# Two-layer Mamba, attention, ternary FFN and top-1 expert network

A Trainium2 kernel in Tile, and a series of changes to it. Each change is traced through the code, then its result is given.

`run` loads all weights and the four batch inputs in `setup`, then calls `mamba0`, `attention` with `bitffn`, `mamba1` and `experts` for each `b`, staggered over the batches, and `experts` stores the result. TensorE does the projections, convolutions, transposes and sums into eight PSUM banks (three `mm`, two `tp`, `y0`, `y1`, `o`), ScalarE does the activations and many copies out of PSUM, VectorE the scans and normalisations, and GpSimd some elementwise work in SBUF. The semaphores are generated from the order in which the Python code issues its reads and writes, so a stage sees `self.x[b]` and `self.h[b]` as the stages issued before it leave them. Tiles of one tag rotate through a fixed number of slots, each padded in SBUF to a multiple of 32 bytes per partition, and a slot passes on once all accessors of its earlier tile are done. The pools `const`, `tok`, `feat` and `scan` take 79648, 20480, 72736 and 36864 bytes per partition, and the Trainium skill's page "SBUF — State Buffer" puts the usable size at 208 KiB, which is 224 less 16 of descriptor scratch.

## The inputs

The reference program's inputs, by name, type and shape:

~~~text
L0_attn_x: float32 [4, 512, 128]
L0_attn_norm_m_w: float32 [128]
L0_attn_in_proj_w: float32 [512, 128]
L0_attn_conv_w: float32 [256, 1, 4]
L0_attn_conv_b: float32 [256]
L0_attn_x_proj_w: float32 [33, 256]
L0_attn_dt_w: float32 [256, 1]
L0_attn_dt_b: float32 [256]
L0_attn_A_log: float32 [256, 16]
L0_attn_D_skip: float32 [256]
L0_attn_out_proj_w: float32 [128, 256]
L0_attn_norm_attn_w: float32 [128]
L0_attn_q_w: float32 [128, 128]
L0_attn_k_w: float32 [64, 128]
L0_attn_v_w: float32 [64, 128]
L0_attn_o_w: float32 [128, 128]
L0_attn_norm_ffn_w: float32 [128]
L0_attn_gate_w: float32 [341, 128]
L0_attn_up_w: float32 [341, 128]
L0_attn_down_w: float32 [128, 341]
L0_ffn_W_fc: float32 [512, 128]
L0_ffn_ln_w: float32 [512]
L0_ffn_ln_b: float32 [512]
L0_ffn_W_proj: float32 [128, 512]
L1_attn_W_in: float32 [128, 512]
L1_attn_conv_w: float32 [4, 1, 256]
L1_attn_conv_b: float32 [256]
L1_attn_W_x: float32 [256, 96]
L1_attn_W_dt: float32 [64, 256]
L1_attn_b_dt: float32 [256]
L1_attn_A_log: float32 [256, 16]
L1_attn_D: float32 [256]
L1_attn_W_out: float32 [256, 128]
L1_ffn_router_w: float32 [128, 8]
L1_ffn_router_b: float32 [8]
L1_ffn_w1: float32 [8, 128, 1024]
L1_ffn_w2: float32 [8, 512, 128]
~~~

## The kernel

This version passes the check below.

~~~python
from contextlib import ExitStack
import concourse.bass as bass
import concourse.tile as tile
from concourse import mybir
from concourse._compat import with_exitstack
from concourse.masks import make_causal_mask, make_identity
F32 = mybir.dt.float32
I32 = mybir.dt.int32
AF = mybir.ActivationFunctionType
ALU = mybir.AluOpType
AX = mybir.AxisListType
PSUM = bass.MemoryType.PSUM
DRAM = bass.MemoryType.DRAM
P = 128
B, T, D = 4, 512, 128
NT = T // P
INNER, NB = 256, 2
NS, KC = 16, 4
DTR1 = 64
HEADS, HD = 4, 32
FFN = 341
FCH = [(0, 128), (128, 128), (256, 85)]
HID, NHC = 512, 4
E, EF = 8, 512
NG = 2
SCALE = HD ** -0.5
NEG = -1e30
_WIDTHS = [
    ("norm_m", 1), ("norm_a", 1), ("norm_f", 1),
    ("cw0", NB * KC), ("cb0", NB), ("db0", NB), ("al0", NB * NS), ("ds0", NB),
    ("lnw", NHC), ("lnb", NHC),
    ("cw1", NB * KC), ("cb1", NB), ("db1", NB), ("al1", NB * NS), ("ds1", NB),
]
COLS, _at = {}, 0
for _n, _w in _WIDTHS:
    COLS[_n] = (_at, _w)
    _at += _w
NV = _at
class Net:
    def __init__(self, ctx, tc, a, out):
        self.tc, self.nc, self.a, self.out = tc, tc.nc, a, out
        pool = lambda name, bufs, **k: ctx.enter_context(tc.tile_pool(name=name, bufs=bufs, **k))
        self.const = pool("const", 1)
        self.tok = pool("tok", 2)
        self.feat = pool("feat", 2)
        self.scan = pool("scan", 2)
        self.small = pool("small", 2)
        self.p_mm = pool("p_mm", 3, space=PSUM)
        self.p_tp = pool("p_tp", 2, space=PSUM)
        self.p_y = pool("p_y", 1, space=PSUM)
        self.p_o = pool("p_o", 1, space=PSUM)
        self.dram = pool("dram", 2, space=DRAM)
        self.x = [None] * B
    def c(self, name, shape, dtype=F32):
        return self.const.tile(shape, dtype, tag=name, name=name)
    def t4(self, name, bufs=None):
        return self.tok.tile([P, NT, D], F32, tag=name, name=name, bufs=bufs)
    def ft(self, name, shape, bufs=None, tag=None):
        return self.feat.tile(shape, F32, tag=tag or name, name=name, bufs=bufs)
    def big(self, name, shape):
        return self.ft(name, shape, tag="big")
    def mm(self, name):
        return self.p_mm.tile([P, T], F32, tag="mm", name=name)
    def mm4(self, name):
        return self.p_mm.tile([P, NT, D], F32, tag="mm", name=name)
    def sm(self, name, shape, bufs=None):
        return self.small.tile(shape, F32, tag=name, name=name, bufs=bufs)
    def vec(self, name):
        at, w = COLS[name]
        return self.vecs[:, at:at + w]
    def load(self, name, shape, view=None):
        t = self.c(f"w_{name}", shape)
        self.nc.sync.dma_start(out=t, in_=self.a[name] if view is None else view)
        return t
    def rows(self, name, chunks):
        w = self.a[name].shape[1]
        return self.load(name, [P, chunks, w], self.a[name].rearrange("(c p) n -> p c n", p=P))
    def setup(self):
        nc = self.nc
        self.load_x(0)
        self.vecs = self.load("vecs", [P, NV])
        self.win0 = self.load("in_proj_t", [D, 2 * INNER])
        self.wx0 = self.rows("x_proj_t", NB)
        self.dtw0 = self.load("dt_row", [1, INNER])
        self.ident = self.c("ident", [P, P])
        make_identity(nc, self.ident)
        self.causal = self.c("causal", [P, P])
        make_causal_mask(nc, self.causal, mask_val=NEG)
        self.nhalf = self.c("nhalf", [P, NT])
        nc.gpsimd.memset(self.nhalf, -0.5)
        self.ones = self.c("ones", [P, P])
        nc.gpsimd.memset(self.ones, 1.0)
        self.index = self.c("index", [P, NT, E])
        nc.gpsimd.iota(
            self.index, pattern=[[0, NT], [1, E]], base=-E, channel_multiplier=0,
            allow_small_or_imprecise_dtypes=True,
        )
        self.diag, self.neg_a = [], []
        for layer in range(2):
            cw = self.vec(f"cw{layer}")
            dg = self.c(f"diag{layer}", [P, NB * KC, P])
            for i in range(NB * KC):
                nc.vector.tensor_scalar(dg[:, i, :], self.ident, cw[:, i:i + 1], None, ALU.mult)
            self.diag.append(dg)
            ex = self.c(f"expa{layer}", [P, NB * NS])
            nc.scalar.activation(ex, self.vec(f"al{layer}"), AF.Exp)
            na = self.c(f"nega{layer}", [P, NB * NS])
            nc.vector.tensor_scalar(na, ex, -1.0, None, ALU.mult)
            self.neg_a.append(na)
        self.wout0 = self.rows("out_proj_t", NB)
        for b in range(1, B):
            self.load_x(b)
        self.wq = self.load("q_t", [D, D])
        self.wk = self.c("w_k_rep", [D, HEADS, HD])
        kt = self.a["k_t"]
        for h in range(HEADS):
            g = h // 2
            nc.sync.dma_start(out=self.wk[:, h, :], in_=kt[:, g * HD:(g + 1) * HD])
        self.wv = self.load("v_t", [D, 2 * HD])
        self.wo = self.load("o_t", [D, D])
        self.wg = self.load("gate_t", [D, FFN])
        self.wu = self.load("up_t", [D, FFN])
        self.wd = self.c("w_down", [P, len(FCH), D])
        for i, (f0, fn) in enumerate(FCH):
            nc.sync.dma_start(out=self.wd[:fn, i, :], in_=self.a["down_t"][f0:f0 + fn, :])
        raw = self.big("raw_fc", [D, HID])
        nc.sync.dma_start(out=raw, in_=self.a["fc_t"])
        self.wfc = self.ternary("fc", raw, [D, HID])
        raw = self.big("raw_pr", [P, NHC, D])
        nc.sync.dma_start(out=raw, in_=self.a["proj_t"].rearrange("(c p) n -> p c n", p=P))
        self.wpr = self.ternary("pr", raw, [P, NHC, D])
        self.win1 = self.load("win1", [D, 2 * INNER])
        self.wx1 = self.rows("wx1", NB)
        self.dtw1 = self.load("wdt1", [DTR1, INNER])
        self.wout1 = self.rows("wout1", NB)
        self.wr = self.load("router_w", [D, E])
        self.br = self.load("router_b", [P, E], self.a["router_b"].partition_broadcast(P))
        self.w1 = self.c("w1", [D, E, 2 * EF])
        self.w2 = self.c("w2", [P, E, EF // P, D])
        for e in range(E):
            nc.sync.dma_start(out=self.w1[:, e, :], in_=self.a["w1"][e])
            nc.sync.dma_start(out=self.w2[:, e, :, :], in_=self.a["w2"][e].rearrange("(c p) n -> p c n", p=P))
    def ternary(self, name, raw, shape):
        nc = self.nc
        col = self.c(f"abs_{name}", [P, 1])
        nc.vector.tensor_reduce(
            col, raw, AX.X if len(shape) == 2 else AX.XY, ALU.add, apply_absolute_value=True
        )
        ps = self.mm(f"abs_ps_{name}")
        nc.tensor.matmul(ps[:, 0:1], lhsT=self.ones, rhs=col, start=True, stop=True)
        thr = self.c(f"thr_{name}", [P, 1])
        nc.vector.tensor_scalar(thr, ps[:, 0:1], 0.5 / (D * HID), 0.5e-6, ALU.mult, ALU.add)
        nthr = self.c(f"nthr_{name}", [P, 1])
        nc.vector.tensor_scalar(nthr, thr, -1.0, None, ALU.mult)
        low = self.big(f"low_{name}", shape)
        nc.vector.tensor_scalar(low, raw, nthr, None, ALU.is_lt)
        w = self.c(f"tern_{name}", shape)
        nc.vector.scalar_tensor_tensor(w, raw, thr, low, ALU.is_gt, ALU.subtract)
        return w
    def load_x(self, b):
        self.x[b] = self.tok.tile([P, NT, D], F32, tag="x", name=f"x_{b}", bufs=B)
        self.nc.sync.dma_start(out=self.x[b], in_=self.a["x"][b].rearrange("(t p) d -> p t d", p=P))
    def rstd(self, name, var, eps):
        nc = self.nc
        ve = self.sm("ve", [P, NT], bufs=4)
        nc.gpsimd.tensor_scalar(ve, var, eps, None, ALU.add)
        r = self.sm("r", [P, NT], bufs=4)
        nc.gpsimd.tensor_tensor(r, ve, self.nhalf, ALU.pow)
        return r
    def moments(self, name, parts):
        nc = self.nc
        mv = self.sm("mv", [P, NT, 2], bufs=4)
        for t, part in enumerate(parts):
            st = self.sm("st", [P, 6], bufs=4)
            nc.vector.bn_stats(st, part)
            nc.vector.bn_aggr(mv[:, t, :], st)
        return mv
    def layernorm(self, name, x):
        nc = self.nc
        mv = self.moments(name, [x[:, t, :] for t in range(NT)])
        r = self.rstd(name, mv[:, :, 1], 1e-5)
        y = self.t4("h", bufs=3) if name == "in" else self.t4("ln")
        for t in range(NT):
            nc.vector.tensor_scalar(
                y[:, t, :], x[:, t, :], mv[:, t, 0:1], r[:, t:t + 1], ALU.subtract, ALU.mult
            )
        return y
    def rmsnorm(self, name, x):
        nc = self.nc
        ss = self.sm("ss", [P, NT], bufs=4)
        y = self.t4("ln")
        for t in range(NT):
            nc.scalar.activation(y[:, t, :], x[:, t, :], AF.Square, scale=D ** -0.5, accum_out=ss[:, t:t + 1])
        r = self.rstd(name, ss, 1e-6)
        for t in range(NT):
            nc.vector.tensor_scalar(y[:, t, :], x[:, t, :], r[:, t:t + 1], None, ALU.mult)
        return y
    def transposed(self, x, scale=None):
        nc = self.nc
        ps = self.p_tp.tile([P, T], F32, tag="tp", name="tp")
        for t in range(NT):
            nc.tensor.transpose(ps[:, t * P:(t + 1) * P], x[:, t, :], self.ident)
        y = self.ft("xT", [P, T])
        if scale is None:
            nc.scalar.copy(y, ps)
        else:
            nc.scalar.activation(y, ps, AF.Identity, scale=scale)
        return y
    def mamba(self, b, layer, xT):
        nc = self.nc
        win, wx, dtw, wout = (
            (self.win0, self.wx0, self.dtw0, self.wout0) if layer == 0
            else (self.win1, self.wx1, self.dtw1, self.wout1)
        )
        dtr = 1 if layer == 0 else DTR1
        cb, db, ds = (self.vec(f"{n}{layer}") for n in ("cb", "db", "ds"))
        diag, neg_a = self.diag[layer], self.neg_a[layer]
        xpad = self.ft("xpad", [P, NB, KC - 1 + T], bufs=1)
        nc.gpsimd.memset(xpad[:, :, 0:KC - 1], 0.0)
        sz = self.ft("sz", [P, NB, T], bufs=1)
        xs = self.ft("xs", [P, NB, T])
        for c in range(NB):
            ps = self.mm("in_ps")
            nc.tensor.matmul(ps, lhsT=win[:, c * P:(c + 1) * P], rhs=xT, start=True, stop=True)
            nc.scalar.copy(xpad[:, c, KC - 1:], ps)
        for c in range(NB):
            ps = self.mm("conv_ps")
            for k in range(KC):
                nc.tensor.matmul(
                    ps, lhsT=diag[:, c * KC + k, :], rhs=xpad[:, c, k:k + T],
                    start=(k == 0), stop=(k == KC - 1),
                )
            nc.scalar.activation(xs[:, c, :], ps, AF.Silu, bias=cb[:, c:c + 1])
        for c in range(NB):
            ps = self.mm("z_ps")
            nc.tensor.matmul(
                ps, lhsT=win[:, INNER + c * P:INNER + (c + 1) * P], rhs=xT, start=True, stop=True
            )
            nc.scalar.activation(sz[:, c, :], ps, AF.Silu)
        rows = dtr + 2 * NS
        ps = self.mm("x_ps")
        for c in range(NB):
            nc.tensor.matmul(
                ps[:rows, :], lhsT=wx[:, c, :], rhs=xs[:, c, :], start=(c == 0), stop=(c == NB - 1)
            )
        sp = self.ft("sp", [DTR1 + 2 * NS, T], bufs=1)
        nc.vector.tensor_copy(sp[:rows, :], ps[:rows, :])
        bcd = self.dram.tile([2, NS, T], F32, tag="bcd", name="bcd")
        nc.sync.dma_start(out=bcd.rearrange("w n t -> (w n) t"), in_=sp[dtr:rows, :])
        v = self.scan.tile([P, NB, T], F32, tag="dbu", name="sp_v", bufs=3)
        e = self.scan.tile([P, NB, T], F32, tag="da", name="sp_e")
        for c in range(NB):
            ps = self.mm("dl_ps")
            nc.tensor.matmul(
                ps, lhsT=dtw[:, c * P:(c + 1) * P], rhs=sp[:dtr, :], start=True, stop=True
            )
            nc.scalar.activation(v[:, c, :], ps, AF.Identity, bias=db[:, c:c + 1])
            nc.scalar.activation(e[:, c, :], ps, AF.Abs, bias=db[:, c:c + 1])
        nc.scalar.activation(e, e, AF.Exp, scale=-1.0)
        ln = self.scan.tile([P, NB, T], F32, tag="dbu", name="sp_l", bufs=3)
        nc.scalar.activation(ln, e, AF.Ln, bias=1.0)
        nc.vector.scalar_tensor_tensor(v, v, 0.0, e, ALU.max, ALU.add)
        nc.gpsimd.tensor_tensor(ln, ln, e, ALU.subtract)
        nc.vector.scalar_tensor_tensor(e, e, -0.5, e, ALU.mult, ALU.mult)
        nc.vector.scalar_tensor_tensor(ln, ln, 0.0, e, ALU.min, ALU.max)
        delta = self.ft("delta", [P, NB, T])
        nc.gpsimd.tensor_tensor(delta, v, ln, ALU.add)
        du = self.ft("du", [P, NB, T], bufs=1)
        nc.gpsimd.tensor_tensor(du, delta, xs, ALU.mult)
        y = [self.p_y.tile([P, T], F32, tag=f"y{c}", name=f"y{c}") for c in range(NB)]
        for n in range(NS):
            if n % NG == 0:
                rep = self.scan.tile([P, 2, NG, T], F32, tag="rep", name="rep")
                for w in range(2):
                    nc.sync.dma_start(
                        out=rep[:, w].rearrange("p n t -> p (n t)"),
                        in_=bcd[w, n:n + NG, :].rearrange("n t -> (n t)").partition_broadcast(P),
                    )
            da = self.scan.tile([P, NB, T], F32, tag="da", name="da")
            hs = self.scan.tile([P, NB, T], F32, tag="dbu", name="hs", bufs=3)
            for c in range(NB):
                nc.scalar.activation(
                    da[:, c, :], delta[:, c, :], AF.Exp, scale=neg_a[:, c * NS + n:c * NS + n + 1]
                )
            b_n = rep[:, 0, n % NG, :].unsqueeze(1).to_broadcast([P, NB, T])
            c_n = rep[:, 1, n % NG, :].unsqueeze(1).to_broadcast([P, NB, T])
            nc.vector.tensor_tensor(hs, du, b_n, ALU.mult)
            for c in range(NB):
                nc.vector.tensor_tensor_scan(
                    hs[:, c, :], da[:, c, :], hs[:, c, :], 0.0, ALU.mult, ALU.add
                )
            nc.gpsimd.tensor_tensor(hs, hs, c_n, ALU.mult)
            for c in range(NB):
                nc.tensor.matmul(
                    y[c], lhsT=self.ident, rhs=hs[:, c, :], start=(n == 0), stop=(n == NS - 1)
                )
        for c in range(NB):
            nc.vector.scalar_tensor_tensor(
                xs[:, c, :], xs[:, c, :], ds[:, c:c + 1], y[c], ALU.mult, ALU.add
            )
        nc.gpsimd.tensor_tensor(xs, xs, sz, ALU.mult)
        po = self.mm4("out_ps")
        for t in range(NT):
            for c in range(NB):
                nc.tensor.matmul(
                    po[:, t, :], lhsT=xs[:, c, t * P:(t + 1) * P], rhs=wout[:, c, :],
                    start=(c == 0), stop=(c == NB - 1),
                )
        return po
    def mamba0(self, b):
        h0 = self.layernorm("in", self.x[b])
        xT = self.transposed(self.rmsnorm("m", h0), self.vec("norm_m"))
        po = self.mamba(b, 0, xT)
        self.nc.vector.tensor_tensor(h0, h0, po, ALU.add)
        self.h[b] = h0
    def attention(self, b):
        nc = self.nc
        h = self.h[b]
        xT = self.transposed(self.rmsnorm("a", h), self.vec("norm_a"))
        qT = self.ft("qT", [P, T], bufs=1)
        ps = self.mm("q_ps")
        nc.tensor.matmul(ps, lhsT=self.wq, rhs=xT, start=True, stop=True)
        nc.scalar.mul(qT, ps, SCALE)
        kT = self.ft("kT", [P, T], bufs=1)
        ps = self.mm("k_ps")
        nc.tensor.matmul(ps, lhsT=self.wk.rearrange("p h d -> p (h d)"), rhs=xT, start=True, stop=True)
        nc.scalar.copy(kT, ps)
        v = self.ft("v", [P, NT, 2 * HD], bufs=1)
        ps = self.mm4("v_ps")
        for t in range(NT):
            nc.tensor.matmul(
                ps[:, t, :2 * HD], lhsT=xT[:, t * P:(t + 1) * P], rhs=self.wv, start=True, stop=True
            )
        nc.scalar.copy(v, ps[:, :, :2 * HD])
        po = self.p_o.tile([P, T], F32, tag="o", name="o_ps")
        for hd in range(HEADS):
            hp = slice(hd * HD, (hd + 1) * HD)
            probs = []
            for i in range(NT):
                nk = (i + 1) * P
                ps = self.mm("s_ps")
                nc.tensor.matmul(
                    ps[:, :nk], lhsT=qT[hp, i * P:nk], rhs=kT[hp, :nk], start=True, stop=True
                )
                nc.vector.tensor_tensor(ps[:, i * P:nk], ps[:, i * P:nk], self.causal, ALU.add)
                nm = self.sm("nm", [P, 1], bufs=4)
                nc.vector.tensor_reduce(nm, ps[:, :nk], AX.X, ALU.max, negate=True)
                pr = self.ft("pr", [P, T], bufs=4)
                s = self.sm("s", [P, 1], bufs=4)
                nc.scalar.activation(pr[:, :nk], ps[:, :nk], AF.Exp, bias=nm, accum_out=s)
                rs = self.sm("rs", [P, 1], bufs=4)
                nc.vector.reciprocal(rs, s)
                nc.vector.tensor_scalar(pr[:, :nk], pr[:, :nk], rs, None, ALU.mult)
                probs.append(pr)
            for j in range(NT):
                w = (NT - j) * P
                tp = self.p_tp.tile([P, T], F32, tag="tp", name="tp")
                for i in range(j, NT):
                    nc.tensor.transpose(
                        tp[:, (i - j) * P:(i - j + 1) * P], probs[i][:, j * P:(j + 1) * P], self.ident
                    )
                pT = self.ft("pT", [P, T])
                nc.scalar.copy(pT[:, :w], tp[:, :w])
                g = hd // 2
                nc.tensor.matmul(
                    po[hp, j * P:], lhsT=v[:, j, g * HD:(g + 1) * HD], rhs=pT[:, :w],
                    start=(j == 0), stop=(j == NT - 1),
                )
        oT = self.ft("oT", [P, T], bufs=1, tag="qT")
        nc.scalar.copy(oT, po)
        ps = self.mm4("oproj_ps")
        for t in range(NT):
            nc.tensor.matmul(
                ps[:, t, :], lhsT=oT[:, t * P:(t + 1) * P], rhs=self.wo, start=True, stop=True
            )
        nc.vector.tensor_tensor(h, h, ps, ALU.add)
        xT = self.transposed(self.rmsnorm("f", h), self.vec("norm_f"))
        hT = self.big("hT", [P, len(FCH), T])
        for i, (f0, fn) in enumerate(FCH):
            pg = self.mm("gate_ps")
            nc.tensor.matmul(pg[:fn, :], lhsT=self.wg[:, f0:f0 + fn], rhs=xT, start=True, stop=True)
            pu = self.mm("up_ps")
            nc.tensor.matmul(pu[:fn, :], lhsT=self.wu[:, f0:f0 + fn], rhs=xT, start=True, stop=True)
            sg = self.ft("sg", [P, T], tag="sa")
            nc.scalar.activation(sg[:fn, :], pg[:fn, :], AF.Silu)
            nc.vector.tensor_tensor(hT[:fn, i, :], sg[:fn, :], pu[:fn, :], ALU.mult)
        ps = self.mm4("down_ps")
        for t in range(NT):
            for i, (f0, fn) in enumerate(FCH):
                nc.tensor.matmul(
                    ps[:, t, :], lhsT=hT[:fn, i, t * P:(t + 1) * P], rhs=self.wd[:fn, i, :],
                    start=(i == 0), stop=(i == len(FCH) - 1),
                )
        nc.vector.tensor_tensor(h, h, ps, ALU.add)
        nc.gpsimd.tensor_tensor(self.x[b], self.x[b], h, ALU.add)
    def bitffn(self, b):
        nc = self.nc
        xT = self.transposed(self.layernorm("b", self.x[b]))
        g = self.big("gelu", [P, NT, HID])
        for t in range(NT):
            ps = self.mm("fc_ps")
            nc.tensor.matmul(ps, lhsT=xT[:, t * P:(t + 1) * P], rhs=self.wfc, start=True, stop=True)
            nc.scalar.activation(g[:, t, :], ps, AF.Gelu)
        mv = self.moments("h", [g[:, t, :] for t in range(NT)])
        r = self.rstd("h", mv[:, :, 1], 1e-5)
        for t in range(NT):
            nc.vector.tensor_scalar(
                g[:, t, :], g[:, t, :], mv[:, t, 0:1], r[:, t:t + 1], ALU.subtract, ALU.mult
            )
        gT = self.big("geluT", [P, NHC, T])
        lw, lb = self.vec("lnw"), self.vec("lnb")
        for c in range(NHC):
            tp = self.p_tp.tile([P, T], F32, tag="tp", name="tp")
            for t in range(NT):
                nc.tensor.transpose(tp[:, t * P:(t + 1) * P], g[:, t, c * P:(c + 1) * P], self.ident)
            nc.scalar.activation(
                gT[:, c, :], tp, AF.Identity, scale=lw[:, c:c + 1], bias=lb[:, c:c + 1]
            )
        ps = self.mm4("proj_ps")
        for t in range(NT):
            for c in range(NHC):
                nc.tensor.matmul(
                    ps[:, t, :], lhsT=gT[:, c, t * P:(t + 1) * P], rhs=self.wpr[:, c, :],
                    start=(c == 0), stop=(c == NHC - 1),
                )
        nc.vector.tensor_tensor(self.x[b], self.x[b], ps, ALU.add)
    def mamba1(self, b):
        xT = self.transposed(self.layernorm("s", self.x[b]))
        po = self.mamba(b, 1, xT)
        self.nc.vector.tensor_tensor(self.x[b], self.x[b], po, ALU.add)
    def experts(self, b):
        nc = self.nc
        xT = self.transposed(self.layernorm("e", self.x[b]))
        ps = self.mm4("router_ps")
        for t in range(NT):
            nc.tensor.matmul(
                ps[:, t, :E], lhsT=xT[:, t * P:(t + 1) * P], rhs=self.wr, start=True, stop=True
            )
        lg = self.sm("lg", [P, NT, E])
        nc.vector.tensor_tensor(lg, ps[:, :, :E], self.br.unsqueeze(1).to_broadcast([P, NT, E]), ALU.add)
        mx = self.sm("mx", [P, NT])
        nc.vector.tensor_reduce(mx, lg, AX.X, ALU.max)
        mxb = mx.unsqueeze(2).to_broadcast([P, NT, E])
        first = self.sm("first", [P, NT, E])
        nc.vector.tensor_tensor(first, lg, mxb, ALU.is_equal)
        nc.vector.tensor_tensor(first, first, self.index, ALU.mult)
        at = self.sm("at", [P, NT])
        nc.vector.tensor_reduce(at, first, AX.X, ALU.min)
        hot = self.sm("hot", [P, NT, E])
        nc.vector.tensor_tensor(hot, self.index, at.unsqueeze(2).to_broadcast([P, NT, E]), ALU.is_equal)
        nc.vector.tensor_tensor(lg, lg, mxb, ALU.subtract)
        nc.scalar.activation(lg, lg, AF.Exp)
        sum_e = self.sm("sum_e", [P, NT])
        nc.vector.tensor_reduce(sum_e, lg, AX.X, ALU.add)
        top = self.sm("top", [P, NT])
        nc.vector.reciprocal(top, sum_e)
        acc = self.t4("acc", bufs=1)
        nc.gpsimd.memset(acc, 0.0)
        for e in range(E):
            yT = self.big("yT", [P, EF // P, T])
            for f in range(EF // P):
                pa = self.mm("a_ps")
                nc.tensor.matmul(
                    pa, lhsT=self.w1[:, e, f * P:(f + 1) * P], rhs=xT, start=True, stop=True
                )
                pg = self.mm("g_ps")
                nc.tensor.matmul(
                    pg, lhsT=self.w1[:, e, EF + f * P:EF + (f + 1) * P], rhs=xT, start=True, stop=True
                )
                sa = self.ft("sa", [P, T])
                nc.scalar.activation(sa, pa, AF.Silu)
                nc.vector.tensor_tensor(yT[:, f, :], sa, pg, ALU.mult)
            ps = self.mm4("w2_ps")
            for t in range(NT):
                for f in range(EF // P):
                    nc.tensor.matmul(
                        ps[:, t, :], lhsT=yT[:, f, t * P:(t + 1) * P], rhs=self.w2[:, e, f, :],
                        start=(f == 0), stop=(f == EF // P - 1),
                    )
            nc.vector.copy_predicated(
                acc, hot[:, :, e:e + 1].bitcast(I32).to_broadcast([P, NT, D]), ps
            )
        nc.gpsimd.tensor_tensor(acc, acc, top.unsqueeze(2).to_broadcast([P, NT, D]), ALU.mult)
        nc.gpsimd.tensor_tensor(acc, acc, self.x[b], ALU.add)
        self.store(b, acc)
    def store(self, b, t):
        self.nc.sync.dma_start(out=self.out[b].rearrange("(t p) d -> p t d", p=P), in_=t)
    def run(self):
        self.h = [None] * B
        self.setup()
        m0, m1, ex = self.mamba0, self.mamba1, self.experts
        def at(b):
            self.attention(b)
            self.bitffn(b)
        for stage, b in [
            (m0, 0), (m0, 1), (at, 0), (m1, 0), (m0, 2), (at, 1), (ex, 0), (m1, 1),
            (m0, 3), (at, 2), (ex, 1), (m1, 2), (at, 3), (ex, 2), (m1, 3), (ex, 3),
        ]:
            stage(b)
@with_exitstack
def tile_net(ctx: ExitStack, tc: tile.TileContext, a, out):
    Net(ctx, tc, a, out).run()
def _layout(i):
    import numpy as np
    g = {k: np.asarray(v) for k, v in i.items()}
    l0, f0, l1, f1 = "L0_attn_", "L0_ffn_", "L1_attn_", "L1_ffn_"
    def col(v):
        v = v.reshape(-1, P, *v.shape[1:])
        return np.swapaxes(v, 0, 1).reshape(P, -1)
    vecs = {
        "norm_m": col(g[l0 + "norm_m_w"]), "norm_a": col(g[l0 + "norm_attn_w"]),
        "norm_f": col(g[l0 + "norm_ffn_w"]), "cw0": col(g[l0 + "conv_w"][:, 0, :]),
        "cb0": col(g[l0 + "conv_b"]), "db0": col(g[l0 + "dt_b"]), "al0": col(g[l0 + "A_log"]),
        "ds0": col(g[l0 + "D_skip"]), "lnw": col(g[f0 + "ln_w"]), "lnb": col(g[f0 + "ln_b"]),
        "cw1": col(g[l1 + "conv_w"][:, 0, :].T), "cb1": col(g[l1 + "conv_b"]),
        "db1": col(g[l1 + "b_dt"]), "al1": col(g[l1 + "A_log"]), "ds1": col(g[l1 + "D"]),
    }
    a = {
        "x": g[l0 + "x"],
        "vecs": np.concatenate([vecs[n] for n, _ in _WIDTHS], axis=1),
        "in_proj_t": g[l0 + "in_proj_w"].T, "x_proj_t": np.roll(g[l0 + "x_proj_w"], 1, axis=0).T,
        "dt_row": g[l0 + "dt_w"].T, "out_proj_t": g[l0 + "out_proj_w"].T,
        "q_t": g[l0 + "q_w"].T, "k_t": g[l0 + "k_w"].T, "v_t": g[l0 + "v_w"].T,
        "o_t": g[l0 + "o_w"].T, "gate_t": g[l0 + "gate_w"].T, "up_t": g[l0 + "up_w"].T,
        "down_t": g[l0 + "down_w"].T, "fc_t": g[f0 + "W_fc"].T, "proj_t": g[f0 + "W_proj"].T,
        "win1": g[l1 + "W_in"], "wx1": g[l1 + "W_x"], "wdt1": g[l1 + "W_dt"],
        "wout1": g[l1 + "W_out"], "router_w": g[f1 + "router_w"], "router_b": g[f1 + "router_b"],
        "w1": g[f1 + "w1"], "w2": g[f1 + "w2"],
    }
    return {k: np.ascontiguousarray(v) for k, v in a.items()}
def kernel(**inputs):
    import concourse.bacc as bacc
    from concourse.bass_utils import run_bass_kernel_spmd
    nc = bacc.Bacc("TRN2", target_bir_lowering=False, num_devices=1)
    arrays = {f"in_{k}": v for k, v in _layout(inputs).items()}
    a = {
        k[3:]: nc.dram_tensor(k, v.shape, mybir.dt.from_np(v.dtype), kind="ExternalInput").ap()
        for k, v in arrays.items()
    }
    out = nc.dram_tensor("out", (B, T, D), F32, kind="ExternalOutput").ap()
    with tile.TileContext(nc) as tc:
        tile_net(tc, a, out)
    r = run_bass_kernel_spmd(nc, [arrays], core_ids=[0])
    return r.results[0]["out"]
~~~

## The check

Each version is built for the chip and then run in the instruction-level simulator with its race detector on. The run must end, and the outputs must be finite and agree with the reference within bounds. A version can fail by a data race (a PSUM bank conflict among them), a semaphore race, a deadlock, NaN or inf, wrong values, a read of memory that it has not written, or a refusal by the build. The simulator fills memory that was never written with NaN and refuses most reads of bytes that still belong to an earlier tile. Tile gives a tile its slot at its first write; tiles of one tag take their slots in the order in which the code first writes them, while other ready work may be reordered; a deadlock over slots is found when the kernel is built.

## Change 1, to the kernel above

~~~diff
--- before.py
+++ after.py
@@ -267,6 +267,7 @@
         nc.gpsimd.tensor_tensor(delta, v, ln, ALU.add)
         du = self.ft("du", [P, NB, T], bufs=1)
         nc.gpsimd.tensor_tensor(du, delta, xs, ALU.mult)
+        yield
         y = [self.p_y.tile([P, T], F32, tag=f"y{c}", name=f"y{c}") for c in range(NB)]
         for n in range(NS):
             if n % NG == 0:
@@ -294,6 +295,7 @@
                 nc.tensor.matmul(
                     y[c], lhsT=self.ident, rhs=hs[:, c, :], start=(n == 0), stop=(n == NS - 1)
                 )
+            yield
         for c in range(NB):
             nc.vector.scalar_tensor_tensor(
                 xs[:, c, :], xs[:, c, :], ds[:, c:c + 1], y[c], ALU.mult, ALU.add
@@ -306,11 +308,12 @@
                     po[:, t, :], lhsT=xs[:, c, t * P:(t + 1) * P], rhs=wout[:, c, :],
                     start=(c == 0), stop=(c == NB - 1),
                 )
+        yield
         return po
     def mamba0(self, b):
         h0 = self.layernorm("in", self.x[b])
         xT = self.transposed(self.rmsnorm("m", h0), self.vec("norm_m"))
-        po = self.mamba(b, 0, xT)
+        po = yield from self.mamba(b, 0, xT)
         self.nc.vector.tensor_tensor(h0, h0, po, ALU.add)
         self.h[b] = h0
     def attention(self, b):
@@ -332,6 +335,7 @@
                 ps[:, t, :2 * HD], lhsT=xT[:, t * P:(t + 1) * P], rhs=self.wv, start=True, stop=True
             )
         nc.scalar.copy(v, ps[:, :, :2 * HD])
+        yield
         po = self.p_o.tile([P, T], F32, tag="o", name="o_ps")
         for hd in range(HEADS):
             hp = slice(hd * HD, (hd + 1) * HD)
@@ -352,6 +356,7 @@
                 nc.vector.reciprocal(rs, s)
                 nc.vector.tensor_scalar(pr[:, :nk], pr[:, :nk], rs, None, ALU.mult)
                 probs.append(pr)
+                yield
             for j in range(NT):
                 w = (NT - j) * P
                 tp = self.p_tp.tile([P, T], F32, tag="tp", name="tp")
@@ -366,6 +371,7 @@
                     po[hp, j * P:], lhsT=v[:, j, g * HD:(g + 1) * HD], rhs=pT[:, :w],
                     start=(j == 0), stop=(j == NT - 1),
                 )
+                yield
         oT = self.ft("oT", [P, T], bufs=1, tag="qT")
         nc.scalar.copy(oT, po)
         ps = self.mm4("oproj_ps")
@@ -384,6 +390,7 @@
             sg = self.ft("sg", [P, T], tag="sa")
             nc.scalar.activation(sg[:fn, :], pg[:fn, :], AF.Silu)
             nc.vector.tensor_tensor(hT[:fn, i, :], sg[:fn, :], pu[:fn, :], ALU.mult)
+        yield
         ps = self.mm4("down_ps")
         for t in range(NT):
             for i, (f0, fn) in enumerate(FCH):
@@ -393,6 +400,7 @@
                 )
         nc.vector.tensor_tensor(h, h, ps, ALU.add)
         nc.gpsimd.tensor_tensor(self.x[b], self.x[b], h, ALU.add)
+        yield
     def bitffn(self, b):
         nc = self.nc
         xT = self.transposed(self.layernorm("b", self.x[b]))
@@ -401,6 +409,7 @@
             ps = self.mm("fc_ps")
             nc.tensor.matmul(ps, lhsT=xT[:, t * P:(t + 1) * P], rhs=self.wfc, start=True, stop=True)
             nc.scalar.activation(g[:, t, :], ps, AF.Gelu)
+        yield
         mv = self.moments("h", [g[:, t, :] for t in range(NT)])
         r = self.rstd("h", mv[:, :, 1], 1e-5)
         for t in range(NT):
@@ -416,6 +425,7 @@
             nc.scalar.activation(
                 gT[:, c, :], tp, AF.Identity, scale=lw[:, c:c + 1], bias=lb[:, c:c + 1]
             )
+            yield
         ps = self.mm4("proj_ps")
         for t in range(NT):
             for c in range(NHC):
@@ -426,7 +436,7 @@
         nc.vector.tensor_tensor(self.x[b], self.x[b], ps, ALU.add)
     def mamba1(self, b):
         xT = self.transposed(self.layernorm("s", self.x[b]))
-        po = self.mamba(b, 1, xT)
+        po = yield from self.mamba(b, 1, xT)
         self.nc.vector.tensor_tensor(self.x[b], self.x[b], po, ALU.add)
     def experts(self, b):
         nc = self.nc
@@ -485,18 +495,28 @@
         self.store(b, acc)
     def store(self, b, t):
         self.nc.sync.dma_start(out=self.out[b].rearrange("(t p) d -> p t d", p=P), in_=t)
+    def dense(self, b):
+        yield from self.attention(b)
+        yield from self.bitffn(b)
     def run(self):
         self.h = [None] * B
         self.setup()
-        m0, m1, ex = self.mamba0, self.mamba1, self.experts
-        def at(b):
-            self.attention(b)
-            self.bitffn(b)
-        for stage, b in [
-            (m0, 0), (m0, 1), (at, 0), (m1, 0), (m0, 2), (at, 1), (ex, 0), (m1, 1),
-            (m0, 3), (at, 2), (ex, 1), (m1, 2), (at, 3), (ex, 2), (m1, 3), (ex, 3),
+        m0, m1, dn, ex = self.mamba0, self.mamba1, self.dense, self.experts
+        for main, other in [
+            (m0(0), None), (m0(1), dn(0)), (m1(0), dn(1)), (m0(2), ex(0)), (m1(1), dn(2)),
+            (m0(3), ex(1)), (m1(2), dn(3)), (m1(3), ex(2)), (None, ex(3)),
         ]:
-            stage(b)
+            together(main, other)
+def steps(g):
+    return {"mamba0": 18, "mamba1": 18, "dense": 39, "experts": 9}[g.__name__]
+def together(*stages):
+    stages = [g for g in stages if g is not None]
+    done = [0] * len(stages)
+    while stages:
+        i = min(range(len(stages)), key=lambda i: (done[i] + 0.5) / steps(stages[i]))
+        done[i] += 1
+        if next(stages[i], stages) is stages:
+            del stages[i], done[i]
 @with_exitstack
 def tile_net(ctx: ExitStack, tc: tile.TileContext, a, out):
     Net(ctx, tc, a, out).run()
~~~

The change adds `yield`s to `mamba`, `attention` and `bitffn`, adds `dense`, and has `run` interleave pairs of stages through `together`. Two things are to be checked: whether a `mm` tile held across a `yield`, such as `po`, leaves the partner stage the slots it needs, and whether each `experts(b)` named in `run`'s list issues its instructions after `mamba1(b)` has updated `self.x[b]`.

`po` is filled by 8 matmuls, `mamba` yields, and the caller's `tensor_tensor` reads it after resuming. Every other `mm` tile has its last reader ahead of the next `yield`. `p_mm` has 3 slots, and the widest need in `dense` is `pg` together with `pu`, 2 tiles. One held tile plus two makes 3, so the partner keeps moving and this place holds.

`mamba0`, `mamba1` and `dense` contain a `yield`, so calling them only makes a generator. `experts` contains none, so calling it runs its whole body. The list in `for main, other in [` is built completely before the first `together(main, other)`, and building it evaluates `ex(0)`, `ex(1)`, `ex(2)` and `ex(3)`.

At that moment only `load_x` has written `self.x[b]`. All four calls normalise, route and reach `self.store(b, acc)` on the unprocessed input, then return `None`, which `together` drops. The other stages update `self.x[b]` afterwards, and nothing stores it again. All of `out` is finite and wrong.

Verdict: it gives wrong values.

Result: the version gave wrong values.

~~~text
output 0 (4, 512, 128): relative error 9.962e-01 (under 2e-2 is asked for); farthest at (1, 167, 85): -0.3997340202331543 for -92.09696197509766
~~~

## Change 2, to the kernel above

~~~diff
--- before.py
+++ after.py
@@ -343,12 +343,12 @@
                     ps[:, :nk], lhsT=qT[hp, i * P:nk], rhs=kT[hp, :nk], start=True, stop=True
                 )
                 nc.vector.tensor_tensor(ps[:, i * P:nk], ps[:, i * P:nk], self.causal, ALU.add)
-                nm = self.sm("nm", [P, 1], bufs=4)
+                nm = self.sm("nm", [P, 1])
                 nc.vector.tensor_reduce(nm, ps[:, :nk], AX.X, ALU.max, negate=True)
                 pr = self.ft("pr", [P, T], bufs=4)
-                s = self.sm("s", [P, 1], bufs=4)
+                s = self.sm("s", [P, 1])
                 nc.scalar.activation(pr[:, :nk], ps[:, :nk], AF.Exp, bias=nm, accum_out=s)
-                rs = self.sm("rs", [P, 1], bufs=4)
+                rs = self.sm("rs", [P, 1])
                 nc.vector.reciprocal(rs, s)
                 nc.vector.tensor_scalar(pr[:, :nk], pr[:, :nk], rs, None, ALU.mult)
                 probs.append(pr)
~~~

The change drops `bufs=4` from the `nm`, `s` and `rs` tiles of `attention`, so each tag takes the default of the `small` pool, two slots. Two things are to be checked: whether every `nm` and `s` tile has its last reader issued without needing a later tile of the same tag, and whether each `rs` is read by its `tensor_scalar` before its slot is rewritten.

`nm` is written by `tensor_reduce` and read once, as `bias=nm` of the `Exp` two tiles further on. `s` is written by that activation through `accum_out=s` and read once, by `nc.vector.reciprocal(rs, s)`. All of these lines stand in one pass of the `i` loop. With two slots, the third tile of either tag waits for the first tile's reader, which is issued two passes earlier and needs no later `nm` or `s`. No circle of waits can form.

`rs` is written by `reciprocal` and read by the `tensor_scalar` on the next line, its only reader. The `rs` of pass `i + 2` takes its slot after that read is complete, since a slot is released only when every accessor of its tile is done. `probs` keeps the four `pr` tiles, already scaled, in four slots of their own; it keeps no `rs`.

The pool also shrinks: three tags lose two 32-byte slots each, 192 bytes per partition. Values and dependences stay the same, with less overlap allowed.

Verdict: it passes the check.

Result: the version passed the check.

## Change 3, to the kernel above

~~~diff
--- before.py
+++ after.py
@@ -162,9 +162,9 @@
         self.nc.sync.dma_start(out=self.x[b], in_=self.a["x"][b].rearrange("(t p) d -> p t d", p=P))
     def rstd(self, name, var, eps):
         nc = self.nc
-        ve = self.sm("ve", [P, NT], bufs=4)
+        ve = self.sm(f"ve_{name}", [P, NT])
         nc.gpsimd.tensor_scalar(ve, var, eps, None, ALU.add)
-        r = self.sm("r", [P, NT], bufs=4)
+        r = self.sm(f"r_{name}", [P, NT])
         nc.gpsimd.tensor_tensor(r, ve, self.nhalf, ALU.pow)
         return r
     def moments(self, name, parts):
~~~

The change gives the `ve` and `r` tiles of `rstd` one tag per caller name, each with the two default slots of `small`. Two things are to be checked: whether the slots of all the `ve_` and `r_` tags fit in SBUF beside the other pools, and whether two slots per tag cover every `r` still to be read by its normalising loop.

`rstd` is called under eight names: `in`, `b`, `s`, `e` from `layernorm`, `m`, `a`, `f` from `rmsnorm`, and `h` from `bitffn`. A `[P, NT]` tile is 16 bytes, padded to 32, so 16 tags with 2 slots take 1024 bytes. `mv`, `st`, `ss`, `nm`, `s`, `rs` take 6 × 128 = 768; `lg`, `first`, `hot` take 768; `mx`, `at`, `sum_e`, `top` take 256. `small` is 2816 bytes. The other pools sum to 209728, and 212544 stays below the about 208 KiB that the Trainium skill's page "SBUF — State Buffer" gives as usable. It fits.

`ve` is read only by the `ALU.pow` instruction that follows it. `r` is returned and read by the four `tensor_scalar` instructions of the caller's normalising loop, which are issued before that caller can call `rstd` under the same name again. The third `r_in`, for example, waits for the loop of the first, issued two `mamba0` calls earlier. Every wait points backwards in the code, so no `r` is overwritten early and no deadlock arises.

Verdict: it passes the check.

Result: the version passed the check.

## Change 4, to the kernel above

~~~diff
--- before.py
+++ after.py
@@ -169,9 +169,9 @@
         return r
     def moments(self, name, parts):
         nc = self.nc
-        mv = self.sm("mv", [P, NT, 2], bufs=4)
+        mv = self.sm(f"mv_{name}", [P, NT, 2])
         for t, part in enumerate(parts):
-            st = self.sm("st", [P, 6], bufs=4)
+            st = self.sm(f"st_{name}", [P, 6])
             nc.vector.bn_stats(st, part)
             nc.vector.bn_aggr(mv[:, t, :], st)
         return mv
~~~

The change gives the `mv` and `st` tiles of `moments` one tag per caller name, each with two slots in place of four shared ones. Two things are to be checked: whether each `st` tile is read by `bn_aggr` before the `NT` loop rewrites its slot, and whether the slots of all the `mv_` and `st_` tags fit in SBUF with the other pools.

Each pass of the `NT` loop writes one `st` with `bn_stats` and reads it with `bn_aggr` on the next line. That is its only reader. With two slots per name, the `bn_stats` of pass `t + 2` waits until the `bn_aggr` of pass `t` is done, and that instruction depends on nothing later. `mv` holds all four columns in one tile; its readers are `rstd` and the caller's normalising loop, and the third `mv` of a name waits only for those of the first. Both tags keep their data until it has been read.

`moments` is called under five names: `in`, `b`, `s`, `e` and `h`. `mv` is 32 bytes and `st` 24 padded to 32, so ten tags with two slots take 640 bytes. `ve`, `r`, `ss`, `nm`, `s`, `rs` take 768, `lg`, `first`, `hot` 768, and `mx`, `at`, `sum_e`, `top` 256, giving 2432 for `small`. The other SBUF pools take 209728, so the sum is 212160, under the usable size of about 208 KiB. The pools fit.

Verdict: it passes the check.

Result: the version passed the check.

## Change 5, to the kernel above

~~~diff
--- before.py
+++ after.py
@@ -384,6 +384,7 @@
             sg = self.ft("sg", [P, T], tag="sa")
             nc.scalar.activation(sg[:fn, :], pg[:fn, :], AF.Silu)
             nc.vector.tensor_tensor(hT[:fn, i, :], sg[:fn, :], pu[:fn, :], ALU.mult)
+        yield
         ps = self.mm4("down_ps")
         for t in range(NT):
             for i, (f0, fn) in enumerate(FCH):
~~~

The change inserts one `yield` in `attention`, between the loop that fills `hT` and the `down_ps` matmuls. Two things are to be checked: whether the call `self.attention(b)` in `at` runs the body of `attention` to its end, and whether `self.x[b]` holds the attention and FFN result by the time `bitffn` reads it.

`attention` had no `yield`, so `self.attention(b)` ran its body. One `yield` anywhere in a function body makes the whole function a generator function. The call in `at` now returns a generator object. `at` neither iterates over it nor keeps it, and Python runs no line of a generator body before the first `next`. For all four values of `b`, not one instruction of `attention` is issued, including those written above the `yield`.

`nc.gpsimd.tensor_tensor(self.x[b], self.x[b], h, ALU.add)` stands near the end of that body. It is the only line that brings `self.h[b]`, which carries the `mamba0` result, the attention and the gated FFN, into `self.x[b]`. `self.bitffn(b)` therefore reads the `self.x[b]` that `load_x` wrote. `mamba1` and `experts` continue from there, and `self.store(b, acc)` still writes every row.

No wait is left open and no unwritten byte is read, so the build and the run end normally. `out` is finite, but the whole first-layer attention block is missing from it.

Verdict: it gives wrong values.

Result: the version gave wrong values.

~~~text
output 0 (4, 512, 128): relative error 5.294e-02 (under 2e-2 is asked for); farthest at (3, 329, 114): -9.993362426757812 for -14.530695915222168
~~~

## Change 6, to the kernel above

~~~diff
--- before.py
+++ after.py
@@ -187,11 +187,12 @@
         return y
     def rmsnorm(self, name, x):
         nc = self.nc
-        ss = self.sm("ss", [P, NT], bufs=4)
+        ss = self.sm(f"ss_{name}", [P, NT])
+        for t in range(NT):
+            sq = self.small.tile([P, D], F32, tag="sq", name="sq", bufs=1)
+            nc.scalar.activation(sq, x[:, t, :], AF.Square, scale=D ** -0.5, accum_out=ss[:, t:t + 1])
+        r = self.rstd(name, ss, 1e-6)
         y = self.t4("ln")
-        for t in range(NT):
-            nc.scalar.activation(y[:, t, :], x[:, t, :], AF.Square, scale=D ** -0.5, accum_out=ss[:, t:t + 1])
-        r = self.rstd(name, ss, 1e-6)
         for t in range(NT):
             nc.vector.tensor_scalar(y[:, t, :], x[:, t, :], r[:, t:t + 1], None, ALU.mult)
         return y
~~~

The change sends the squares in `rmsnorm` to a one-slot scratch tile `sq`, tags `ss` by name, and allocates `y` after `rstd`. Two things are to be checked: whether the single `sq` slot is released between iterations although only `accum_out` is used afterwards, and whether the added `sq` and `ss_` slots fit in SBUF beside the other pools.

Each of the four passes writes one `sq` with the `Square` activation, and nothing reads `sq`. A slot is released once all accessors of its tile are done, and here the activation is the sole accessor. The next pass's activation waits for that one, which precedes it in the same ScalarE queue, so the single slot turns over. The sum goes to a column of `ss` through `accum_out`, a separate tile read by `rstd`. `y` is now first written by the `tensor_scalar` loop, which reads `x` and `r` and never needed the squares, so the result is unchanged.

`sq` takes one slot of 128 × 4 = 512 bytes. `ss` has three names, `m`, `a`, `f`, with two 32-byte slots each, 192 bytes. `ve`, `r`, `mv`, `st`, `nm`, `s`, `rs` take 7 × 128 = 896, `lg`, `first`, `hot` 768, and `mx`, `at`, `sum_e`, `top` 256. `small` comes to 2624 bytes. With 209728 for the other SBUF pools the sum is 212352, below the usable size of about 208 KiB.

Verdict: it passes the check.

Result: the version passed the check.

## Change 7, on top of change 2

~~~diff
--- before.py
+++ after.py
@@ -44,7 +44,7 @@
         self.tok = pool("tok", 2)
         self.feat = pool("feat", 2)
         self.scan = pool("scan", 2)
-        self.small = pool("small", 2)
+        self.small = pool("small", 4)
         self.p_mm = pool("p_mm", 3, space=PSUM)
         self.p_tp = pool("p_tp", 2, space=PSUM)
         self.p_y = pool("p_y", 1, space=PSUM)
@@ -63,8 +63,8 @@
         return self.p_mm.tile([P, T], F32, tag="mm", name=name)
     def mm4(self, name):
         return self.p_mm.tile([P, NT, D], F32, tag="mm", name=name)
-    def sm(self, name, shape, bufs=None):
-        return self.small.tile(shape, F32, tag=name, name=name, bufs=bufs)
+    def sm(self, name, shape):
+        return self.small.tile(shape, F32, tag=name, name=name)
     def vec(self, name):
         at, w = COLS[name]
         return self.vecs[:, at:at + w]
@@ -162,16 +162,16 @@
         self.nc.sync.dma_start(out=self.x[b], in_=self.a["x"][b].rearrange("(t p) d -> p t d", p=P))
     def rstd(self, name, var, eps):
         nc = self.nc
-        ve = self.sm("ve", [P, NT], bufs=4)
+        ve = self.sm(f"ve_{name}", [P, NT])
         nc.gpsimd.tensor_scalar(ve, var, eps, None, ALU.add)
-        r = self.sm("r", [P, NT], bufs=4)
+        r = self.sm(f"r_{name}", [P, NT])
         nc.gpsimd.tensor_tensor(r, ve, self.nhalf, ALU.pow)
         return r
     def moments(self, name, parts):
         nc = self.nc
-        mv = self.sm("mv", [P, NT, 2], bufs=4)
+        mv = self.sm(f"mv_{name}", [P, NT, 2])
         for t, part in enumerate(parts):
-            st = self.sm("st", [P, 6], bufs=4)
+            st = self.sm(f"st_{name}", [P, 6])
             nc.vector.bn_stats(st, part)
             nc.vector.bn_aggr(mv[:, t, :], st)
         return mv
@@ -187,11 +187,12 @@
         return y
     def rmsnorm(self, name, x):
         nc = self.nc
-        ss = self.sm("ss", [P, NT], bufs=4)
+        ss = self.sm(f"ss_{name}", [P, NT])
+        for t in range(NT):
+            sq = self.small.tile([P, D], F32, tag="sq", name="sq", bufs=1)
+            nc.scalar.activation(sq, x[:, t, :], AF.Square, scale=D ** -0.5, accum_out=ss[:, t:t + 1])
+        r = self.rstd(name, ss, 1e-6)
         y = self.t4("ln")
-        for t in range(NT):
-            nc.scalar.activation(y[:, t, :], x[:, t, :], AF.Square, scale=D ** -0.5, accum_out=ss[:, t:t + 1])
-        r = self.rstd(name, ss, 1e-6)
         for t in range(NT):
             nc.vector.tensor_scalar(y[:, t, :], x[:, t, :], r[:, t:t + 1], None, ALU.mult)
         return y
@@ -366,7 +367,7 @@
                     po[hp, j * P:], lhsT=v[:, j, g * HD:(g + 1) * HD], rhs=pT[:, :w],
                     start=(j == 0), stop=(j == NT - 1),
                 )
-        oT = self.ft("oT", [P, T], bufs=1, tag="qT")
+        oT = self.ft("oT", [P, T], bufs=1)
         nc.scalar.copy(oT, po)
         ps = self.mm4("oproj_ps")
         for t in range(NT):
~~~

The change makes four slots the `small` default, removes `bufs` from `sm`, tags `rstd`, `moments` and `rmsnorm` tiles by name, adds `sq`, and gives `oT` its own tag. Two things are to be checked: whether every remaining call of `sm` matches its new signature, and whether the enlarged `small` pool and the separate `oT` slot fit in SBUF with the other pools.

`sm` now takes `name` and `shape` only. The calls for `ve_`, `r_`, `mv_`, `st_` and `ss_` pass two arguments, as do `nm`, `s`, `rs` and the seven tiles of `experts`. `sq` needs `bufs=1` and goes to `self.small.tile` directly. No call carries an argument that the signature lacks, so the first place holds.

`rstd` has eight names, `moments` five and `rmsnorm` three, which makes 8 + 8 + 5 + 5 + 3 = 29 tags. Four 32-byte slots each give 3712 bytes. `nm`, `s`, `rs`, `mx`, `at`, `sum_e`, `top` add 7 × 128 = 896; `lg`, `first`, `hot` add 3 × 512 = 1536; `sq` adds 512. `small` needs 6656 bytes per partition.

`oT` no longer shares the slot of `qT`, so `feat` grows by 2048 to 74784. With `const` 79648, `tok` 20480 and `scan` 36864, the pools ahead of `small` take 211776 of the 212992 bytes in 208 KiB. At most 1216 remain for 6656, and the build cannot place `small`.

Verdict: the build refuses it.

Result: the version was refused by the build.

~~~text
ValueError: Not enough space for pool "small" with 6.5 kb per partition, max_allocated=0 in MemoryType.SB. There was 1.03125 kb per partition left
  Pool allocated at kernel.py:42
  line 543, in kernel: tile_net(tc, a, out)
~~~

## Change 8, to the kernel above

~~~diff
--- before.py
+++ after.py
@@ -267,6 +267,7 @@
         nc.gpsimd.tensor_tensor(delta, v, ln, ALU.add)
         du = self.ft("du", [P, NB, T], bufs=1)
         nc.gpsimd.tensor_tensor(du, delta, xs, ALU.mult)
+        yield
         y = [self.p_y.tile([P, T], F32, tag=f"y{c}", name=f"y{c}") for c in range(NB)]
         for n in range(NS):
             if n % NG == 0:
@@ -294,6 +295,7 @@
                 nc.tensor.matmul(
                     y[c], lhsT=self.ident, rhs=hs[:, c, :], start=(n == 0), stop=(n == NS - 1)
                 )
+            yield
         for c in range(NB):
             nc.vector.scalar_tensor_tensor(
                 xs[:, c, :], xs[:, c, :], ds[:, c:c + 1], y[c], ALU.mult, ALU.add
@@ -306,11 +308,12 @@
                     po[:, t, :], lhsT=xs[:, c, t * P:(t + 1) * P], rhs=wout[:, c, :],
                     start=(c == 0), stop=(c == NB - 1),
                 )
+        yield
         return po
     def mamba0(self, b):
         h0 = self.layernorm("in", self.x[b])
         xT = self.transposed(self.rmsnorm("m", h0), self.vec("norm_m"))
-        po = self.mamba(b, 0, xT)
+        po = yield from self.mamba(b, 0, xT)
         self.nc.vector.tensor_tensor(h0, h0, po, ALU.add)
         self.h[b] = h0
     def attention(self, b):
@@ -332,6 +335,7 @@
                 ps[:, t, :2 * HD], lhsT=xT[:, t * P:(t + 1) * P], rhs=self.wv, start=True, stop=True
             )
         nc.scalar.copy(v, ps[:, :, :2 * HD])
+        yield
         po = self.p_o.tile([P, T], F32, tag="o", name="o_ps")
         for hd in range(HEADS):
             hp = slice(hd * HD, (hd + 1) * HD)
@@ -352,6 +356,7 @@
                 nc.vector.reciprocal(rs, s)
                 nc.vector.tensor_scalar(pr[:, :nk], pr[:, :nk], rs, None, ALU.mult)
                 probs.append(pr)
+                yield
             for j in range(NT):
                 w = (NT - j) * P
                 tp = self.p_tp.tile([P, T], F32, tag="tp", name="tp")
@@ -366,6 +371,7 @@
                     po[hp, j * P:], lhsT=v[:, j, g * HD:(g + 1) * HD], rhs=pT[:, :w],
                     start=(j == 0), stop=(j == NT - 1),
                 )
+                yield
         oT = self.ft("oT", [P, T], bufs=1, tag="qT")
         nc.scalar.copy(oT, po)
         ps = self.mm4("oproj_ps")
@@ -384,6 +390,7 @@
             sg = self.ft("sg", [P, T], tag="sa")
             nc.scalar.activation(sg[:fn, :], pg[:fn, :], AF.Silu)
             nc.vector.tensor_tensor(hT[:fn, i, :], sg[:fn, :], pu[:fn, :], ALU.mult)
+        yield
         ps = self.mm4("down_ps")
         for t in range(NT):
             for i, (f0, fn) in enumerate(FCH):
@@ -393,6 +400,7 @@
                 )
         nc.vector.tensor_tensor(h, h, ps, ALU.add)
         nc.gpsimd.tensor_tensor(self.x[b], self.x[b], h, ALU.add)
+        yield
     def bitffn(self, b):
         nc = self.nc
         xT = self.transposed(self.layernorm("b", self.x[b]))
@@ -401,6 +409,7 @@
             ps = self.mm("fc_ps")
             nc.tensor.matmul(ps, lhsT=xT[:, t * P:(t + 1) * P], rhs=self.wfc, start=True, stop=True)
             nc.scalar.activation(g[:, t, :], ps, AF.Gelu)
+        yield
         mv = self.moments("h", [g[:, t, :] for t in range(NT)])
         r = self.rstd("h", mv[:, :, 1], 1e-5)
         for t in range(NT):
@@ -416,6 +425,7 @@
             nc.scalar.activation(
                 gT[:, c, :], tp, AF.Identity, scale=lw[:, c:c + 1], bias=lb[:, c:c + 1]
             )
+            yield
         ps = self.mm4("proj_ps")
         for t in range(NT):
             for c in range(NHC):
@@ -426,7 +436,7 @@
         nc.vector.tensor_tensor(self.x[b], self.x[b], ps, ALU.add)
     def mamba1(self, b):
         xT = self.transposed(self.layernorm("s", self.x[b]))
-        po = self.mamba(b, 1, xT)
+        po = yield from self.mamba(b, 1, xT)
         self.nc.vector.tensor_tensor(self.x[b], self.x[b], po, ALU.add)
     def experts(self, b):
         nc = self.nc
@@ -454,6 +464,7 @@
         nc.vector.tensor_reduce(sum_e, lg, AX.X, ALU.add)
         top = self.sm("top", [P, NT])
         nc.vector.reciprocal(top, sum_e)
+        yield
         acc = self.t4("acc", bufs=1)
         nc.gpsimd.memset(acc, 0.0)
         for e in range(E):
@@ -480,23 +491,34 @@
             nc.vector.copy_predicated(
                 acc, hot[:, :, e:e + 1].bitcast(I32).to_broadcast([P, NT, D]), ps
             )
+            yield
         nc.gpsimd.tensor_tensor(acc, acc, top.unsqueeze(2).to_broadcast([P, NT, D]), ALU.mult)
         nc.gpsimd.tensor_tensor(acc, acc, self.x[b], ALU.add)
         self.store(b, acc)
     def store(self, b, t):
         self.nc.sync.dma_start(out=self.out[b].rearrange("(t p) d -> p t d", p=P), in_=t)
+    def dense(self, b):
+        yield from self.attention(b)
+        yield from self.bitffn(b)
     def run(self):
         self.h = [None] * B
         self.setup()
-        m0, m1, ex = self.mamba0, self.mamba1, self.experts
-        def at(b):
-            self.attention(b)
-            self.bitffn(b)
-        for stage, b in [
-            (m0, 0), (m0, 1), (at, 0), (m1, 0), (m0, 2), (at, 1), (ex, 0), (m1, 1),
-            (m0, 3), (at, 2), (ex, 1), (m1, 2), (at, 3), (ex, 2), (m1, 3), (ex, 3),
+        m0, m1, dn, ex = self.mamba0, self.mamba1, self.dense, self.experts
+        for main, other in [
+            (m0(0), None), (m0(1), dn(0)), (m1(0), dn(1)), (m0(2), ex(0)), (m1(1), dn(2)),
+            (m0(3), ex(1)), (m1(2), dn(3)), (m1(3), ex(2)), (None, ex(3)),
         ]:
-            stage(b)
+            together(main, other)
+def steps(g):
+    return {"mamba0": 18, "mamba1": 18, "dense": 39, "experts": 9}[g.__name__]
+def together(*stages):
+    stages = [g for g in stages if g is not None]
+    done = [0] * len(stages)
+    while stages:
+        i = min(range(len(stages)), key=lambda i: (done[i] + 0.5) / steps(stages[i]))
+        done[i] += 1
+        if next(stages[i], stages) is stages:
+            del stages[i], done[i]
 @with_exitstack
 def tile_net(ctx: ExitStack, tc: tile.TileContext, a, out):
     Net(ctx, tc, a, out).run()
~~~

The change turns `mamba`, `attention`, `bitffn` and `experts` into generators, adds `dense`, and has `run` interleave pairs of stages through `together`. Two things are to be checked: whether tiles held across a `yield` in tags both stages use, such as `mm` and `xT`, leave the partner enough slots, and whether every stage reads `self.h[b]` and `self.x[b]` after the stage that produces them.

`po` is the one `mm` tile live across a `yield`. Of the 3 slots, 2 remain, and the partner's widest need is 2: `pg` with `pu` in `dense`, `pa` with `pg` in `experts`. `experts` keeps its `xT` until its last expert, 1 of 2 slots; `mamba` reads its own `xT` entirely before its first `yield`. `mamba0` holds one `h` tile and `dense` another, 2 of 3 slots. The scan keeps `xs`, `sz`, `delta`, `du`, `rep` and `y`, tags that neither partner uses. `dense` keeps `g` and `gT` in both `big` slots, and `mamba` takes none. No entry pairs two stages of one kind.

Every stage now contains a `yield`, so the calls in the list of `run` execute nothing. `together` exhausts both generators before the next entry starts. `m0(b)` stands in entries 1, 2, 4, 6; `dn(b)` in 2, 3, 5, 7; `m1(b)` in 3, 5, 7, 8; `ex(b)` in 4, 6, 8, 9. For each `b` the four entries strictly increase, so `self.h[b]` and `self.x[b]` are updated before they are read. `steps` only weights the choice of the next stage.

Verdict: it passes the check.

Result: the version passed the check.

## Change 9, to the kernel above

~~~diff
--- before.py
+++ after.py
@@ -454,6 +454,7 @@
         nc.vector.tensor_reduce(sum_e, lg, AX.X, ALU.add)
         top = self.sm("top", [P, NT])
         nc.vector.reciprocal(top, sum_e)
+        yield
         acc = self.t4("acc", bufs=1)
         nc.gpsimd.memset(acc, 0.0)
         for e in range(E):
@@ -480,6 +481,7 @@
             nc.vector.copy_predicated(
                 acc, hot[:, :, e:e + 1].bitcast(I32).to_broadcast([P, NT, D]), ps
             )
+            yield
         nc.gpsimd.tensor_tensor(acc, acc, top.unsqueeze(2).to_broadcast([P, NT, D]), ALU.mult)
         nc.gpsimd.tensor_tensor(acc, acc, self.x[b], ALU.add)
         self.store(b, acc)
~~~

The change inserts two `yield`s in `experts`, one before `acc` is allocated and one at the end of each expert's iteration. Two things are to be checked: whether the call `stage(b)` in `run` carries `experts` through to `self.store(b, acc)`, and whether `xT`, `hot` and `top` stay valid from before the first `yield` to their last readers.

`run` calls `stage(b)` and ignores what comes back. With a `yield` in its body, `experts` is a generator function, so for `ex` that call builds a generator object and returns. Nothing calls `next` on it, and no line of the body runs, neither those above the first `yield` nor those below it. `m0`, `at` and `m1` are still ordinary functions and issue everything.

`self.store(b, acc)` is the last line of `experts`, and `store` holds the only DMA whose destination is `self.out[b]`. None of the four calls reaches it, so no instruction writes any of the 4 × 512 × 128 elements of `out`. `xT`, `hot` and `top` are never allocated either; their lifetimes across the `yield` do not come into play.

The remaining instructions wait on nothing from `experts`, so the kernel builds and runs to its end. The simulator fills never-written memory with NaN, and the whole output is left in that state.

Verdict: it produces NaN or inf.

Result: the version produced NaN or inf.

~~~text
output 0 (4, 512, 128): relative error nan (under 2e-2 is asked for); farthest at (0, 0, 0): nan for -17.904958724975586; 262144 of 262144 elements are not finite
~~~

## Change 10, on top of change 6

~~~diff
--- before.py
+++ after.py
@@ -162,9 +162,9 @@
         self.nc.sync.dma_start(out=self.x[b], in_=self.a["x"][b].rearrange("(t p) d -> p t d", p=P))
     def rstd(self, name, var, eps):
         nc = self.nc
-        ve = self.sm("ve", [P, NT], bufs=4)
+        ve = self.sm(f"ve_{name}", [P, NT])
         nc.gpsimd.tensor_scalar(ve, var, eps, None, ALU.add)
-        r = self.sm("r", [P, NT], bufs=4)
+        r = self.sm(f"r_{name}", [P, NT])
         nc.gpsimd.tensor_tensor(r, ve, self.nhalf, ALU.pow)
         return r
     def moments(self, name, parts):
~~~

The change gives the `ve` and `r` tiles of `rstd` one tag per caller name with two slots each, beside the existing `sq` and `ss_` tiles. Two things are to be checked: whether two slots per tag hold each `r` until its normalising loop has read it, and whether the padded slots of all `small` tags fit in the SBUF left by the other pools.

`r` is written by `ALU.pow` and read by the four `tensor_scalar` instructions of its caller's loop, before that caller can reach `rstd` again under the same name. The third tile of a tag waits for readers issued two calls earlier. `ve` has one reader, the `ALU.pow` instruction that follows it. Two slots per name hold every value long enough.

Slots are padded to 32 bytes per partition. `rstd` has eight names, so `ve_` and `r_` make 16 tags with 2 slots, 1024 bytes, where two shared tags with 4 slots took 256. `ss_` has three names, 192 bytes, and `sq` one slot of 512. `mv`, `st`, `nm`, `s`, `rs` take 5 × 128 = 640, `lg`, `first`, `hot` 768, and `mx`, `at`, `sum_e`, `top` 256. `small` needs 3392 bytes.

`const`, `tok`, `feat` and `scan` already take 209728, and 209728 + 3392 = 213120. The Trainium skill's page "SBUF — State Buffer" leaves 224 − 16 = 208 KiB, 212992 bytes at most, which is at least 128 too few. `small` is the last SBUF pool opened, and it cannot be placed.

Verdict: the build refuses it.

Result: the version was refused by the build.

~~~text
ValueError: Not enough space for pool "small" with 3.3125 kb per partition, max_allocated=0 in MemoryType.SB. There was 3.03125 kb per partition left
  Pool allocated at kernel.py:42
  line 543, in kernel: tile_net(tc, a, out)
~~~

## Change 11, on top of change 8

~~~diff
--- before.py
+++ after.py
@@ -356,7 +356,6 @@
                 nc.vector.reciprocal(rs, s)
                 nc.vector.tensor_scalar(pr[:, :nk], pr[:, :nk], rs, None, ALU.mult)
                 probs.append(pr)
-                yield
             for j in range(NT):
                 w = (NT - j) * P
                 tp = self.p_tp.tile([P, T], F32, tag="tp", name="tp")
@@ -371,7 +370,6 @@
                     po[hp, j * P:], lhsT=v[:, j, g * HD:(g + 1) * HD], rhs=pT[:, :w],
                     start=(j == 0), stop=(j == NT - 1),
                 )
-                yield
         oT = self.ft("oT", [P, T], bufs=1, tag="qT")
         nc.scalar.copy(oT, po)
         ps = self.mm4("oproj_ps")
~~~

The change removes the two `yield`s inside the head loop of `attention`, so all heads are issued in one step of `dense`. Two things are to be checked: whether `together` still runs both stages to their end with `steps` giving 39 for `dense`, and whether the longer step can obtain all its `mm`, `tp` and `pr` slots while the paired `mamba` stage is suspended.

`attention` keeps its `yield`s after `v`, after `hT` and after the final add, and `bitffn` has five, so `dense` now yields 8 times. `steps` is used only in the key `(done[i] + 0.5) / steps(stages[i])`; a stage leaves the list when `next` returns the default `stages`. With 39 as divisor, the key of `dense` reaches at most 8.5 / 39 = 0.22, so `dense` is exhausted early and `mamba` then runs alone through its remaining steps. Both end, and the order of the entries in `run` is untouched.

The long step is the second of `dense`, chosen at 1.5 / 39 = 0.038 when `mamba` has taken one step and stands at 1.5 / 18 = 0.083. At that point `mamba` holds no `mm` tile, since `po` comes after the scan, and it takes no further `tp` slot and never a `pr` slot. `s_ps` needs one of 3 `mm` slots, `pg` with `pu` two, `tp` one of 2. A head fills the 4 `pr` slots, and the next head's tiles wait only for that head's transposes, issued earlier in the same step.

Verdict: it passes the check.

Result: the version passed the check.
